# A change to a kernel

A Trainium2 kernel in raw Bass. Each change is traced through the code before it is run; then its result is given, and at the end why.

## The inputs

The reference program's inputs, by name, type and shape:

~~~text
x: float32 [128, 64, 128]
ctx_1024: float32 [128, 64, 128]
mask_BxS2_bf0: bool [128, 64]
L0_xattn_Wq: float32 [128, 1024]
L0_xattn_Wk: float32 [128, 1024]
L0_xattn_Wv: float32 [128, 1024]
L0_xattn_Wo: float32 [1024, 128]
L0_xattn_bo: float32 [128]
L0_ffn_ln_g: float32 [128]
L0_ffn_ln_b: float32 [128]
L0_ffn_rW: float32 [128, 8]
L0_ffn_rb: float32 [8]
L0_ffn_W1: float32 [8, 128, 256]
L0_ffn_b1: float32 [8, 256]
L0_ffn_W2: float32 [8, 256, 128]
L0_ffn_b2: float32 [8, 128]
~~~

## The kernel

This version passes the check below. Parts that the changes do not touch are left out, as marked.

~~~python
from contextlib import ExitStack
import concourse.bass as bass
from concourse import mybir
F32 = mybir.dt.float32
F32R = mybir.dt.float32r
BF16 = mybir.dt.bfloat16
U8 = mybir.dt.uint8
I32 = mybir.dt.int32
ALU = mybir.AluOpType
ACT = mybir.ActivationFunctionType
AX_X = mybir.AxisListType.X
P = 128
LN_EPS = 1e-5
NEG = -3.3895313892515355e38
TILE = 256
PAD_TOKEN = 20000.0
RING = 5
# ... lines 18 to 25 left out
ORDER_START = ["P2"] + [f"K{i}{a}" for i in (2, 3) for a in range(4)]
# ... lines 27 to 30 left out
def unit_owner(name):
    if name[0] == "K":
        return (0, 1) if name[2] == "0" else (1, 0)
    if name[0] == "V":
        return (2, 0)
    if name[0] == "P":
        return (2, 1)
    return {"T": (1, 0), "RZ": (1, 0), "RL": (0, 1), "RX": (0, 1)}[name if name[0] == "R" else "T"]
def total(order, who=None):
    return len(order) if who is None else sum(unit_owner(name)[who] for name in order)
class Group:
    def __init__(self, order, previous, base):
        self.order, self.previous, self.base = order, previous, base
# ... lines 44 to 47 left out
    def done(self, name, who=None):
        return self.count(who, self.order.index(name) + 1)
# ... lines 50 to 53 left out
        before = self.order[n] if n >= 0 else self.previous[n]
# ... lines 55 to 58 left out
    def bank(self, name):
        return (self.phase + self.order.index(name)) % RING
def xattn_ffn_kernel(nc, x, ctx_in, mask, Wq, Wk, Wv, Wo, bo, ln_g, ln_b, rW, rb, W1, b1, W2, b2, out):
    B, S, D = x.shape
    INNER = Wq.shape[1]
    DH = 64
    H = INNER // DH
    E, _, HF = W1.shape
    FC = HF // P
    NP = B * S // P
    GP = 4
    NG = NP // GP
    TG = GP * P
    NTOK = B * S
# ... lines 73 to 83 stand in the diff
            return es.enter_context(nc.sbuf_tensor(name, shape, dt))
        def sem(name):
            return es.enter_context(nc.semaphore(name))
        xs = sb("xs", [P, NP, D])
        c_in = sb("c_in", [P, GP, D])
        z = sb("z", [P, GP, D])
        SUB = 2 * P
        zT = [sb(f"zT{i}", [P, SUB]) for i in range(2)]
# ... lines 92 to 95 left out
        Nh = sb("Nh", [P, 2, H // 2, D], F32R)
        Nl = sb("Nl", [P, 2, H // 2, D], F32R)
        kf = sb("kf", [P, H, TG])
        kfs = [kf[:, 8 * i:8 * i + 8, :].rearrange("p h t -> p (h t)").rearrange("p (h t) -> p h t", t=2 * P)
               for i in range(2)]
        vf = [sb(f"vf{i}", [P, 2, H // 2, D]) for i in range(2)]
        pr = [sb(f"pr{i}", [P, H, S]) for i in range(2)]
        pT = sb("pT", [P, H // 2, P])
        mask_b = sb("mask_b", [P, NP, S], BF16)
        B1, B2 = FC * D, FC * D + FC
        experts = sb("experts", [P, E, 2 * HF + B2 + D])
        upper_b = sb("upper_b", [P, P], BF16)
        ones_b = sb("ones_b", [P, P], BF16)
        b2_parts = sb("b2_parts", [3, E, D], BF16)
# ... lines 110 to 118 stand in the diff
        vec_rows = sb("vec_rows", [E * FC + 2, P])
        vec_cols = sb("vec_cols", [P, E * FC + 2])
        b1c = vec_cols[:, 0:E * FC]
        gc = vec_cols[:, E * FC:E * FC + 1]
        bc = vec_cols[:, E * FC + 1:E * FC + 2]
        bc_wide = sb("bc_wide", [P, P])
        b1_sum = sb("b1_sum", [P, E * FC])
        rW_g = sb("rW_g", [P, E])
        rb_sum = sb("rb_sum", [P, E])
        rank = sb("rank", [P, E])
        region = sb("region", [P, E])
        half = sb("half", [P, 2 * GP])
# ... lines 131 to 144 left out
        wgt = sb("wgt", [P, 2, NP])
# ... lines 146 to 149 left out
        wq_s = kf[:, 0:2, :]
        wk_s = kf[:, 2:4, :]
# ... lines 152 to 160 stand in the diff
        cursor = [0]
        def part(*shape):
# ... lines 163 to 165 left out
            cols = flat[:, cursor[0]:cursor[0] + n]
# ... lines 167 to 194 left out
        tile_e_i = sb("tile_e_i", [P, NT], I32)
        next_i = sb("next_i", [P, E], I32)
# ... lines 197 to 202 stand in the diff
        ring = bank[0:RING]
        s_ps = bank[5:7]
        o_ps = bank[7]
# ... lines 206 to 215 stand in the diff
        sc_ps = sem("sc_ps")
        sm_st = sem("sm_st")
# ... lines 218 to 237 left out
        fold_ps, fold_ok = sem("fold_ps"), sem("fold_ok")
# ... lines 239 to 245 left out
        b2_ok = sem("b2_ok")
# ... lines 247 to 251 left out
        stored = sem("stored")
        block = es.enter_context(nc.Block())
# ... lines 254 to 259 stand in the diff
        start = Group(ORDER_START, None, lambda who: 0)
        tail = Group(ORDER_TAIL, ORDER_LAST,
                     lambda who: after_first(who) + total(ORDER, who) * (NG - 2) + total(ORDER_LAST, who))
        def group_of(g, first=False, last=False):
            if first:
                return Group(ORDER_FIRST, ORDER_START, lambda who: total(ORDER_START, who))
            return Group(ORDER_LAST if last else ORDER, ORDER,
                         lambda who: after_first(who) + total(ORDER, who) * (g - 1))
        @block.sync
# ... lines 269 to 279 stand in the diff
            sp.wait_ge(consts, CONSTS)
            sp.dma_start(slots[E * REGION:E * REGION + TILE, :].rearrange("(j p) c -> p j c", p=P),
                         pad_rows[:, :, :]).then_inc(pad_ok, 16)
            sp.wait_ge(st_ok, 9)
            sp.dma_start(xs[:, GP:2 * GP, :], x_t[:, GP:2 * GP, :]).then_inc(ld_x, 16)
            def load_next(gr, g, last=False):
                sp.wait_ge(unit, gr.done("P0"))
                sp.dma_start(c_in[:, :, :], c_t[:, bass.ds(g * GP + GP, GP), :]).then_inc(ld_c, 16)
                if not last:
                    sp.wait_ge(st_ok, 9 * g + 18)
                    sp.dma_start(xs[:, bass.ds(g * GP + 2 * GP, GP), :],
                                 x_t[:, bass.ds(g * GP + 2 * GP, GP), :]).then_inc(ld_x, 16)
# ... lines 292 to 324 left out
            with aligned_loop(mybir.EngineType.SP, 0, NG // 4 - 1) as gg:
                for buf in range(4):
                    g = 4 * gg + buf
                    sp.wait_ge(fin, FIN * g + FIN)
                    sp.dma_start(out_t[:, bass.ds(g * GP, GP), :], xs[:, bass.ds(g * GP, GP), :]).then_inc(stored, 16)
                    load_y(g + 4, buf)
            for g in range(NG - 4, NG):
                sp.wait_ge(fin, FIN * g + FIN)
                sp.dma_start(out_t[:, g * GP:g * GP + GP, :], xs[:, g * GP:g * GP + GP, :]).then_inc(stored, 16)
            sp.wait_ge(stored, 16 * NG)
# ... lines 335 to 343 stand in the diff
            pool.memset(group_step[:, :], float(2 * TG)).then_inc(consts, 1)
            pool.memset(pad_rows[:, :, :], 0.0).then_inc(consts, 1)
            for e in range(E):
                pool.memset(rank[:, e:e + 1], float(E - e)).then_inc(consts, 1)
                pool.memset(region[:, e:e + 1], float(REGION * e)).then_inc(consts, 1)
            pool.iota(zrow[:, :, D], pattern=[[1, GP]], base=0, channel_multiplier=2 * GP,
                      allow_small_or_imprecise_dtypes=True).then_inc(consts, 1)
            pool.iota(pad_ix[:, :, :], pattern=[[TILE, DEEP], [P, TILE // P]], base=2 * NTOK, channel_multiplier=1,
# ... lines 352 to 372 stand in the diff
                pool.tensor_tensor(idle_p[:, q:q + 1], half[:, 0:1], half[:, 0:1], ALU.mult).then_inc(idle_ok, 1)
            def deviations(m, n, dev):
                wide = m["rs"].shape[1]
                pool.tensor_tensor(m["rs"][:, :], m["ve"][:, :], half[:, 0:wide], ALU.pow).then_inc(dev, 1)
            def centre(m, src, dst, mid):
                pool.tensor_tensor(dst, src, m["mv"][:, :, 0].unsqueeze(2).to_broadcast([P, GP, D]),
                                   ALU.subtract).then_inc(mid, 1)
            def scaled(rs, src, dst, done):
                pool.tensor_tensor(dst, src, rs.unsqueeze(2).to_broadcast([P, GP, D]), ALU.mult).then_inc(done, GP)
            def prep(g, transposed=None, between=None, ahead=None):
                if transposed is not None:
                    pool.wait_ge(unit, transposed)
                rows = xs[:, bass.ds(g * GP, GP), :]
# ... lines 386 to 411 left out
            def x1_base(r):
# ... lines 413 to 416 left out
                pool.tensor_tensor(xs[:, bass.ds(r * GP, GP), :], xs[:, bass.ds(r * GP, GP), :], xp[:, :, :],
                                   ALU.add).then_inc(base_ok, 1)
            def send_rows(rows, ix, first, end):
                for q in range(first, end):
                    k, t = q // GP, q % GP
                    pool.indirect_dma_start(
                        out=slots, out_offset=bass.IndirectOffsetOnAxis(ap=ix[:, k, t:t + 1], axis=0),
                        in_=rows[:, t, :], in_offset=None).then_inc(sent, 16)
            def send_at(r, gr, name, q):
                pool.wait_ge(unit, gr.done(name))
                before_scatter(r, q)
                send_rows(zrow, slot_ix, q, q + 1)
            def send(r, rows=zrow, ix=slot_ix, upto=2 * GP):
                pool.wait_ge(zn_ok, GP * r + GP)
                if not (isinstance(r, int) and r == 0):
                    pool.wait_ge(tok_ok, r)
# ... lines 433 to 441 stand in the diff
            x1_base(0)
            send(0, upto=1)
            send_at(0, group_of(1), "V33", 1)
            send_at(0, group_of(2), "P0", 2)
            prep(3, group_of(2).done("P0"), between=lambda: send_at(0, group_of(2), "V00", 3),
# ... lines 447 to 484 left out
            pool.wait_ge(att_ps, 2 * NP)
# ... lines 486 to 488 left out
            for s in range(NT):
# ... lines 490 to 492 left out
                for j in range(TJ):
                    pool.indirect_dma_start(
                        out=mixed, out_offset=bass.IndirectOffsetOnAxis(ap=ix_i[buf][:, j:j + 1], axis=0),
# ... lines 496 to 509 stand in the diff
                act.activation(zT[par][:, :], ps[:, 0:SUB], ACT.Copy).then_inc(act_ev, 1)
                act.activation(cTh[par][:, :], ps[:, SUB:2 * SUB], ACT.Copy).then_inc(act_ev, 1)
            def key_unit(gr, name):
                act.wait_ge(unit, gr.done(name))
                u = 4 * (int(name[1]) % 2) + int(name[2])
# ... lines 515 to 534 stand in the diff
            def r_exp(r):
                act.wait_ge(lg_ok, r + 1)
                act.activation(rt[:, 1], rt[:, 0], ACT.Exp).then_inc(ex_ok, 1)
            def t_unit(gr, name, n, t):
# ... lines 539 to 546 stand in the diff
                if k == 0 and not (isinstance(n, int) and n < 2):
                    act.wait_ge(att_ps, 2 * n - 2)
                par_h, q4 = k // 2, k % 2
                for b in range(2):
                    act.activation(vf[par][64 * par_h:64 * par_h + 64, b, 4 * q4:4 * q4 + 4, :],
                                   ring[gr.bank(name)][64 * b:64 * b + 64, :].rearrange("p (j n) -> p j n", n=D),
                                   ACT.Copy).then_inc(act_ev, 1)
# ... lines 554 to 556 left out
                               ACT.Exp).then_inc(exped, 1)
            def group(g, first=False, last=False):
# ... lines 559 to 569 stand in the diff
                        t_unit(gr, f"T{i}0", n - 1, 0)
                    value_unit(gr, f"V{i}0", n, par)
# ... lines 572 to 581 left out
                    if keyed:
                        key_unit(gr, f"K{i}1")
                    value_unit(gr, f"V{i}2", n, par)
                    if keyed:
                        key_unit(gr, f"K{i}2")
                    if keyed and i % 2 == 1:
                        key_unit(gr, f"K{i}3")
                    value_unit(gr, f"V{i}3", n, par)
# ... lines 590 to 598 stand in the diff
                group(g)
            group(NG - 1, last=True)
            for t in range(2):
                t_unit(tail, f"T0{t}", NP - 1, t)
            r_unit(tail)
            r_exp(NG - 1)
            def hi_part(s, deep):
# ... lines 606 to 608 left out
                act.activation(z_hi[deep], bank[deep % 2][:, 0:TILE], ACT.Copy).then_inc(ch_hi, 1)
# ... lines 610 to 637 left out
            def scale_second(g, buf):
                act.wait_ge(yl[buf], 4 * (g - buf) + 16)
                for t in range(GP):
                    act.activation(y_in[buf][:, 1, t, :], y_in[buf][:, 1, t, :], ACT.Copy,
                                   scale=wgt[:, 1, bass.ds(g * GP + t, 1)]).then_inc(ysc, 1)
# ... lines 643 to 647 left out
        def _(pe):
            def split_product(ps, lh, ll, rh, rl):
# ... lines 650 to 684 stand in the diff
                    pe.wait_ge(dve_ev if before[0] else act_ev, before[1])
            def input_unit(gr, name, g, half):
                ring_free(gr, name)
                ps = ring[gr.bank(name)]
                pe.wait_ge(z_ok, GP * g + GP)
                for t in range(2):
                    pe.transpose(ps[:, t * P:(t + 1) * P], z[:, 2 * half + t, :], ident[:, :])
                pe.wait_ge(ld_c, 16 * g + 16)
# ... lines 693 to 734 left out
            def attend(n, par):
                if not (isinstance(n, int) and n == 0):
                    pe.wait_ge(att_ok, n)
                for t in range(2):
                    for j in range(4 * t, 4 * t + 4):
                        for b in range(2):
                            last = pe.matmul(o_ps[64 * b:64 * b + 64, 0:D], pT[:, j, 64 * b:64 * b + 64],
                                             vf[par][:, b, j, :], start=(j == 0), stop=(j == H // 2 - 1),
                                             skip_group_check=True)
                    last.then_inc(att_ps, 1)
            def scores(n, i):
                par, at = i // 2, P * (i % 2)
                heads = [s_ps[hf][:, :].rearrange("p (h s) -> p h s", s=S) for hf in range(2)]
                mrow = mask_b[:, n, :].unsqueeze(1).to_broadcast([P, 8, S])
# ... lines 749 to 762 stand in the diff
                toks = slice(P * (i % 2), P * (i % 2) + P)
                heads = (slice(None), k // 2, slice(4 * (k % 2), 4 * (k % 2) + 4), slice(None))
                split_product(ring[gr.bank(name)][:, :].rearrange("p (j n) -> p j n", n=D),
                              cTh[par][:, toks], cTl[par][:, toks], Nh[heads], Nl[heads]).then_inc(unit, 1)
            def key_unit(gr, name):
                ring_free(gr, name)
                u, par = 4 * (int(name[1]) % 2) + int(name[2]), 1 - int(name[1]) // 2
                for a in range(2):
                    last = split_product(ring[gr.bank(name)][:, SUB * a:SUB * (a + 1)], Ah[:, 2 * u + a, :],
                                         Al[:, 2 * u + a, :], cTh[par][:, :], cTl[par][:, :])
                last.then_inc(unit, 1)
            def group(g, first=False, last=False):
                gr, r = group_of(g, first, last), g - 1
                kept = start if first else group_of(0, True) if isinstance(g, int) and g == 1 else group_of(g - 1)
                for i in range(GP):
                    n, par = GP * g + i, i % 2
                    if f"P{i}" in gr.order:
                        input_unit(gr, f"P{i}", g + i // 2, 1 - i // 2)
                    if first and i == 0:
# ... lines 782 to 787 stand in the diff
                    keyed = not (last and i >= 2)
# ... lines 789 to 791 left out
                    if keyed:
                        if i % 2 == 0:
                            pe.wait_ge(dve_ev, gr.done(f"P{i}", 1))
                        key_unit(gr, f"K{i}0")
# ... lines 796 to 805 left out
                    if keyed:
                        key_unit(gr, f"K{i}2")
                    if not (first and i == 0):
                        pe.wait_ge(act_ev, gr.done(f"T{i}1", 0))
# ... lines 810 to 812 left out
                    if keyed and i % 2 == 1:
                        key_unit(gr, f"K{i}3")
# ... lines 815 to 827 stand in the diff
                group(g)
            group(NG - 1, last=True)
            for t in range(2):
                t_half(tail, f"T0{t}", NP - 1, 1, t)
            pe.wait_ge(act_ev, tail.done("T01", 0))
            attend(NP - 1, 1)
# ... lines 834 to 840 left out
            last.then_inc(fold_ps, 1)
# ... lines 842 to 886 left out
        def _(dve):
            def norm_stats(src, m, done, g):
                for t in range(GP):
                    dve.bn_stats(m["st"][:, t, :], src(t)).then_inc(done, 1)
                dve.wait_ge(done, 9 * g + 4)
                dve.memset(idle[:, :], 0.0)
                for t in range(GP):
                    dve.bn_aggr(m["mv"][:, t, :], m["st"][:, t, :]).then_inc(done, 1)
                dve.wait_ge(done, 9 * g + 8)
                dve.tensor_scalar(m["ve"][:, 0:GP], m["mv"][:, :, 1], LN_EPS, None, ALU.add).then_inc(done, 1)
            def twice_normed(r):
                dve.tensor_scalar(norm[1]["ve"][:, GP:2 * GP], norm[1]["mv"][:, :, 1], 1.0 + LN_EPS, LN_EPS * LN_EPS,
                                  ALU.mult, ALU.add).then_inc(s2_ok, 1)
# ... lines 900 to 962 stand in the diff
                                  ALU.subtract).then_inc(dve_ev, 1)
            def key_unit(gr, name):
                dve.wait_ge(unit, gr.done(name))
                u, par = 4 * (int(name[1]) % 2) + int(name[2]), 1 - int(name[1]) // 2
                dve.tensor_copy(kfs[par][:, 2 * u:2 * u + 2, :],
                                ring[gr.bank(name)].rearrange("p (h t) -> p h t", h=2)).then_inc(dve_ev, 1)
            def add_attention(n):
                dve.wait_ge(att_ps, 2 * n + 2)
                dve.tensor_tensor(xs[:, n, :], o_ps[:, 0:D], xs[:, n, :], ALU.add).then_inc(att_ok, 1)
            def shift_half(n, par, t):
                hs = slice(8 * t, 8 * t + 8)
                src = s_ps[t][:, :].rearrange("p (h s) -> p h s", s=S)
                dve.wait_ge(sc_ps, 2 * n + t + 1)
                dve.reduce_max(mx[:, par, hs], src, AX_X).then_inc(sm_st, 1)
# ... lines 977 to 1060 left out
            def group(g, first=False, last=False):
                gr, r = group_of(g, first, last), g - 1
                second = isinstance(g, int) and g == 1
                kept = group_of(0, True) if second else group_of(g - 1)
                for i in range(GP):
                    n, par = GP * g + i, i % 2
                    if not (first and i < 2):
                        if i == 2:
                            dve.wait_ge(bo_ok, g + 1)
# ... lines 1070 to 1075 stand in the diff
                        twice_normed(r)
                    if i == 2 and not first and not second:
# ... lines 1078 to 1080 left out
                    if i == 3 and not first:
                        route_a(gr, r, first=second)
                    if not (first and i < 2):
                        dve.wait_ge(unit, (gr if i else kept).done(f"T{i - 1 if i else 3}1"))
                    shift_half(n, par, 0)
                    shift_half(n, par, 1)
                    if f"K{i}0" in gr.order:
                        key_unit(gr, f"K{i}0")
                    if i == 3 and not first:
# ... lines 1090 to 1108 stand in the diff
                group(g)
            group(NG - 1, last=True)
            add_attention(NP - 2)
            add_attention(NP - 1)
            dve.wait_ge(att_ok, NP)
            norm_stats(lambda t: xs[:, (NG - 1) * GP + t, :], norm[1], s1_ok, NG - 1)
            twice_normed(NG - 1)
            dve.wait_ge(r1_ok, NG)
            for t in range(GP):
                dve.tensor_scalar(zlast[:, t, 0:D], xs[:, (NG - 1) * GP + t, :], norm[1]["mv"][:, t, 0:1],
                                  norm[1]["rs"][:, GP + t:GP + t + 1], ALU.subtract, ALU.mult).then_inc(zn_ok, 1)
# ... lines 1120 to 1147 left out
            step(dve.scalar_tensor_tensor(out=tile_row, in0=tile_e, scalar=float(REGION), in1=tile_st,
                                          op0=ALU.mult, op1=ALU.add))
            step(dve.tensor_copy(tile_row_i[:, :], tile_row))
            step(dve.tensor_scalar(tile_code, tile_e, -1.0, float(E), ALU.mult, ALU.add))
# ... lines 1152 to 1154 left out
            route_b(NG - 1)
            dve.wait_ge(fold_ps, 2)
# ... lines 1157 to 1163 stand in the diff
                src = experts[:, bass.ds(e, 1), :].rearrange("p a c -> p (a c)")
                if not isinstance(s, int) or s >= DEEP:
                    dve.wait_ge(dn_ps, s - DEEP + 1)
                dve.tensor_copy(w_r[deep], src[:, 0:2 * HF]).then_inc(wc_ok, 1)
                dve.tensor_copy(w_f[deep], src[:, 2 * HF:2 * HF + B2]).then_inc(wc_ok, 1)
                dve.tensor_copy(w_b[deep][:, :], b2_parts[:, bass.ds(e, 1), :].rearrange("p a d -> p (a d)")).then_inc(
                    wc_ok, 1)
            def lo_part(s, deep):
# ... lines 1172 to 1174 left out
                dve.tensor_tensor(z_lo[deep], bank[deep % 2][:, 0:TILE], z_hi[deep].bitcast(F32),
                                  ALU.subtract).then_inc(cl_lo, 1)
# ... lines 1177 to 1183 left out
            def places(s, deep):
# ... lines 1185 to 1202 left out
            def add_experts(g, buf):
# ... lines 1204 to 1211 left out
                base = xs[:, bass.ds(g * GP, GP), :]
# ... lines 1213 to 1238 left out
~~~

## The check

Each version is built for the chip and then run in the instruction-level simulator with its race detector on. The run must end, and the outputs must be finite and agree with the reference within bounds. A version can fail by a data race, a semaphore race, a deadlock, NaN or inf, wrong values, a read of memory that it has not written, or a refusal by the build. The simulator fills memory that was never written with NaN and refuses most reads of bytes that still belong to an earlier tile.

## Change 1, to the kernel above

~~~diff
--- before.py
+++ after.py
@@ -73,11 +73,12 @@
     REGION = NTOK + TILE
     NB_MAX = NTOK // TILE
     NT = 2 * NTOK // TILE + E
+    HS = S // 2
     assert S == 64 and D == P and H == 16 and E == 8 and FC == 2 and NG == 16 and NT % 8 == 0
     x_t = x.rearrange("(n two) s d -> (two s) n d", two=2)
     c_t = ctx_in.rearrange("(n two) s d -> (two s) n d", two=2)
     out_t = out.rearrange("(n two) s d -> (two s) n d", two=2)
-    CONSTS = 9 + 2 * E + 3 + 7
+    CONSTS = 8 + 2 * E + 3 + 4
     TAB_NEXT, TAB_ALL = 1, 19
     with ExitStack() as es:
         def sb(name, shape, dt=F32):
@@ -110,9 +111,9 @@
         not_first = sb("not_first", [3, 2])
         ident = sb("ident", [P, P])
         ident_b = sb("ident_b", [P, P], BF16)
+        turned_b = sb("turned_b", [P, P], BF16)
         causal = sb("causal", [P, P])
         causal_q = sb("causal_q", [P, S])
-        sel2 = sb("sel2", [2, P], BF16)
         bo_b = sb("bo_b", [P, D])
         rb_b = sb("rb_b", [P, E])
         rW_s = sb("rW_s", [P, E])
@@ -152,9 +153,8 @@
         wv_s = kf[:, 4:6, :]
         wo_s = kf[:, 6:8, :].rearrange("p a (j n) -> p (a j) n", n=D)
         wT = kf[:, 8:14, :].rearrange("p (w a) (j n) -> p w (a j) n", w=3, n=P)
-        mask_raw = es.enter_context(nc.sbuf_tensor("mask_raw", [2, NP, S], U8))
-        mask_row = vf[0][0:2, :, :, :].rearrange("p a j n -> p (a j n)").bitcast(BF16).rearrange(
-            "p (n s) -> p n s", s=S)
+        mask_all = sb("mask_all", [P, NP, S], U8)
+        warm_b = sb("warm_b", [P, 512], BF16)
         w1_raw = vf[1][:, :, :, :].rearrange("p a j n -> p (a j n)").rearrange("p (e f) -> p e f", f=HF)
         zlast = pr[0][:, :, :].rearrange("p h s -> p (h s)")[:, 0:GP * (D + 2)].rearrange("p (t c) -> p t c", t=GP)
         flat = kf[:, :, :].rearrange("p h t -> p (h t)")
@@ -197,6 +197,7 @@
         ix_i = [sb(f"ix_i{i}", [P, TJ], I32) for i in range(DEEP)]
         pad_ix = sb("pad_ix", [P, DEEP, TJ])
         k_tile = sb("k_tile", [P, NB_MAX])
+        mask_rows = nc.dram_tensor("mask_rows", [2, NP, S], U8, kind="Internal").ap()
         slots = nc.dram_tensor("slots", [REGION * E + TILE, D + 2], F32, kind="Internal").ap()
         mixed = nc.dram_tensor("mixed", [2 * B * S + DEEP * TILE, D], F32, kind="Internal").ap()
         bank = [es.enter_context(nc.psum_tensor(f"bank{i}", [P, 512], F32)) for i in range(8)]
@@ -206,10 +207,11 @@
         ld_w = [sem(f"ld_w{i}") for i in range(4)]
         ld_c = sem("ld_c")
         ld_m, ld_v, ld_e, ld_x, ld_b = (sem(n) for n in ("ld_m", "ld_v", "ld_e", "ld_x", "ld_b"))
-        consts, pro_t, pro_tc, pro_m, pro_h, pro_l = (
-            sem(n) for n in ("consts", "pro_t", "pro_tc", "pro_m", "pro_h", "pro_l"))
-        mrow_ok, mk_ps, mk_ok, cq_ok, vec_ps, vec_ok, w1_ok = (
-            sem(n) for n in ("mrow_ok", "mk_ps", "mk_ok", "cq_ok", "vec_ps", "vec_ok", "w1_ok"))
+        consts, id_ok, pro_t, pro_ta, pro_td, pro_m, pro_h, pro_l = (
+            sem(n) for n in ("consts", "id_ok", "pro_t", "pro_ta", "pro_td", "pro_m", "pro_h", "pro_l"))
+        e1_ok = sem("e1_ok")
+        warm_ok, mk_ok, cq_ok, vec_ps, vec_ok, w1_ok = (
+            sem(n) for n in ("warm_ok", "mk_ok", "cq_ok", "vec_ps", "vec_ok", "w1_ok"))
         unit = sem("unit")
         act_ev = sem("act_ev")
         dve_ev = sem("dve_ev")
@@ -254,6 +256,10 @@
         def aligned_loop(engine, first, end):
             return nc.Fori(first, end, engines=[engine], head_slot={engine: 0})
         ROUTE = 23
+        T_BANK = (0, 1, 2, 3, 5, 6)
+        F_BANK = (4, 5, 6, 7, 7, 5, 6, 7)
+        def quarter(k):
+            return slice(4 * (k // 2 % 2), 4 * (k // 2 % 2) + 4)
         FIN = GP + 1
         def after_first(who):
             return total(ORDER_START, who) + total(ORDER_FIRST, who)
@@ -269,11 +275,11 @@
         def _(sp):
             sp.dma_start(wq_s, Wq.rearrange("d (a n) -> d a n", a=2)).then_inc(ld_w[0], 16)
             sp.dma_start(wk_s, Wk.rearrange("d (a n) -> d a n", a=2)).then_inc(ld_w[1], 16)
+            sp.dma_start(xs[:, 0:GP, :], x_t[:, 0:GP, :]).then_inc(ld_x, 16)
+            sp.dma_start(c_in[:, :, :], c_t[:, 0:GP, :]).then_inc(ld_c, 16)
             sp.dma_start(wv_s, Wv.rearrange("d (a n) -> d a n", a=2)).then_inc(ld_w[2], 16)
             sp.dma_start(wo_s, Wo.rearrange("(j p) n -> p j n", p=P)).then_inc(ld_w[3], 16)
-            sp.dma_start(xs[:, 0:GP, :], x_t[:, 0:GP, :]).then_inc(ld_x, 16)
-            sp.dma_start(c_in[:, :, :], c_t[:, 0:GP, :]).then_inc(ld_c, 16)
-            sp.dma_start(w1_raw, W1.rearrange("e d f -> d e f")).then_inc(ld_e, 16)
+            sp.dma_start(experts[:, :, 0:HF], W1.rearrange("e d f -> d e f")).then_inc(ld_e, 16)
             for e in range(E):
                 sp.dma_start(experts[:, e, 2 * HF:2 * HF + FC * D].rearrange("p (c n) -> p c n", n=D),
                              W2[e].rearrange("(c p) n -> p c n", p=P)).then_inc(ld_e, 16)
@@ -335,9 +341,11 @@
         @block.gpsimd
         def _(pool):
             pool.memset(ident[:, :], 0.0).then_inc(consts, 1)
+            pool.wait_ge(consts, 1)
+            pool.affine_select(out=ident[:, :], in_=ident[:, :], compare_op=ALU.not_equal, fill=1.0,
+                               base=0, pattern=[[-1, P]], channel_multiplier=1).then_inc(id_ok, 1)
             pool.memset(ident_b[:, :], 0.0).then_inc(consts, 1)
             pool.memset(causal[:, :], 0.0).then_inc(consts, 1)
-            pool.memset(sel2[:, :], 1.0).then_inc(consts, 1)
             pool.memset(half[:, :], -0.5).then_inc(consts, 1)
             pool.memset(upper_b[:, :], 1.0).then_inc(consts, 1)
             pool.memset(ones_b[:, :], 1.0).then_inc(consts, 1)
@@ -352,21 +360,14 @@
                       allow_small_or_imprecise_dtypes=True).then_inc(consts, 1)
             pool.iota(k_tile[:, :], pattern=[[TILE, NB_MAX]], base=0, channel_multiplier=0,
                       allow_small_or_imprecise_dtypes=True).then_inc(consts, 1)
-            pool.wait_ge(consts, CONSTS - 7)
+            pool.wait_ge(consts, CONSTS - 4)
             pool.memset(pad_rows[:, :, D:D + 1], PAD_TOKEN).then_inc(consts, 1)
             pool.affine_select(out=upper_b[:, :], in_=upper_b[:, :], compare_op=ALU.is_gt, fill=0.0,
                                base=0, pattern=[[1, P]], channel_multiplier=-1).then_inc(consts, 1)
-            pool.affine_select(out=ident[:, :], in_=ident[:, :], compare_op=ALU.not_equal, fill=1.0,
-                               base=0, pattern=[[-1, P]], channel_multiplier=1).then_inc(consts, 1)
             pool.affine_select(out=ident_b[:, :], in_=ident_b[:, :], compare_op=ALU.not_equal, fill=1.0,
                                base=0, pattern=[[-1, P]], channel_multiplier=1).then_inc(consts, 1)
             pool.affine_select(out=causal[:, :], in_=causal[:, :], compare_op=ALU.is_ge, fill=NEG,
                                base=0, pattern=[[-1, P]], channel_multiplier=1).then_inc(consts, 1)
-            pool.affine_select(out=sel2[:, :], in_=sel2[:, :], compare_op=ALU.is_ge, fill=0.0,
-                               base=0, pattern=[[1, P]], channel_multiplier=-S).then_inc(consts, 1)
-            pool.wait_ge(consts, CONSTS - 1)
-            pool.affine_select(out=sel2[:, :], in_=sel2[:, :], compare_op=ALU.is_ge, fill=0.0,
-                               base=S - 1, pattern=[[-1, P]], channel_multiplier=S).then_inc(consts, 1)
             def before_scatter(r, q=0):
                 if not (isinstance(r, int) and r == 0):
                     pool.wait_ge(idle_ok, 2 * GP * (r - 1) + q + 1)
@@ -433,9 +434,19 @@
                 pool.wait_ge(ix_ok, r + 1)
                 before_scatter(r)
                 send_rows(rows, ix, 0, upto)
+            def split_w1():
+                pool.wait_ge(ld_e, 16 * (E + 1))
+                pool.wait_ge(vec_ok, 1)
+                high, low = experts[:, :, 0:HF], experts[:, :, HF:2 * HF]
+                pool.tensor_scalar(low, high, gc, None, ALU.mult).then_inc(e1_ok, 1)
+                pool.wait_ge(e1_ok, 1)
+                pool.tensor_copy(high.bitcast(F32R), low).then_inc(e1_ok, 1)
+                pool.wait_ge(e1_ok, 2)
+                pool.tensor_tensor(low.bitcast(F32R), low, high, ALU.subtract).then_inc(e1_ok, 1)
             pool.wait_ge(ld_v, 16 * 7)
             prep(0)
             prep(1, group_of(0, True).done("P0"))
+            split_w1()
             prep(2, group_of(1).done("P0"))
             x1_centre(0, first=True)
             z2_rows(0, first=True)
@@ -496,14 +507,18 @@
                         in_=y_sb[buf][:, j, :], in_offset=None).then_inc(out_s[buf], 16)
         @block.scalar
         def _(act):
-            act.dma_start(mask_raw[:, :, :], mask.rearrange("(n two) s -> two n s", two=2)).then_inc(ld_m, 16)
+            act.dma_start(mask_rows, mask.rearrange("(n two) s -> two n s", two=2)).then_inc(ld_m, 16)
             act.dma_start(vec_rows[0:E * FC, :], b1.rearrange("e (c p) -> (e c) p", p=P)).then_inc(ld_v, 16)
             act.dma_start(vec_rows[E * FC:E * FC + 1, :], ln_g.rearrange("(a d) -> a d", a=1)).then_inc(ld_v, 16)
             act.dma_start(vec_rows[E * FC + 1:E * FC + 2, :], ln_b.rearrange("(a d) -> a d", a=1)).then_inc(ld_v, 16)
             act.dma_start(bo_b[:, :], bo.rearrange("(a d) -> a d", a=1).to_broadcast([P, D])).then_inc(ld_v, 16)
             act.dma_start(rb_b[:, :], rb.rearrange("(a d) -> a d", a=1).to_broadcast([P, E])).then_inc(ld_v, 16)
             act.dma_start(rW_s[:, :], rW).then_inc(ld_v, 16)
-            act.dma_start(experts[:, :, 2 * HF + B2:], b2.rearrange("(a e) d -> a e d", a=1).to_broadcast([P, E, D])).then_inc(ld_v, 16)
+            act.dma_start(experts[0:3, :, 2 * HF + B2:], b2.rearrange("(a e) d -> a e d", a=1).to_broadcast([3, E, D])).then_inc(ld_v, 16)
+            act.wait_ge(ld_m, 16)
+            for two in range(2):
+                act.dma_start(mask_all[64 * two:64 * two + 64, :, :],
+                              mask_rows[two:two + 1, :, :].to_broadcast([S, NP, S])).then_inc(ld_m, 16)
             def input_unit(gr, name, par):
                 act.wait_ge(unit, gr.done(name))
                 ps = ring[gr.bank(name)]
@@ -515,20 +530,23 @@
                 par = 1 - int(name[1]) // 2
                 act.activation(kfs[par][:, 2 * u:2 * u + 2, :],
                                ring[gr.bank(name)].rearrange("p (h t) -> p h t", h=2), ACT.Copy).then_inc(act_ev, 1)
-            for k in range(3):
+            def turned(k):
                 act.wait_ge(pro_t, k + 1)
                 act.activation(wT[:, k // 2, 4 * (k % 2):4 * (k % 2) + 4, :],
-                               bank[k].rearrange("p (j n) -> p j n", n=P), ACT.Copy).then_inc(pro_tc, 1)
+                               bank[T_BANK[k]].rearrange("p (j n) -> p j n", n=P), ACT.Copy).then_inc(pro_ta, 1)
             Ap = Ah[:, :, :].rearrange("p (q two) d -> p two q d", two=2)
-            for k in range(8):
+            def folded(k):
                 act.wait_ge(pro_m, k + 1)
-                src = bank[k].rearrange("p (j n) -> p j n", n=D)
+                src = bank[F_BANK[k]].rearrange("p (j n) -> p j n", n=D)
                 if k < 4:
-                    act.activation(Ap[:, k // 2, 4 * (k % 2):4 * (k % 2) + 4, :], src, ACT.Copy,
-                                   scale=DH ** -0.5).then_inc(pro_h, 1)
+                    act.activation(Ap[:, k % 2, quarter(k), :], src, ACT.Copy, scale=DH ** -0.5).then_inc(pro_h, 1)
                 else:
-                    act.activation(Nh[:, (k - 4) // 2, 4 * (k % 2):4 * (k % 2) + 4, :], src,
-                                   ACT.Copy).then_inc(pro_h, 1)
+                    act.activation(Nh[:, k % 2, quarter(k), :], src, ACT.Copy).then_inc(pro_h, 1)
+            for k in range(3):
+                turned(k)
+            for k in range(4):
+                folded(k)
+            turned(4)
             def r_unit(gr):
                 act.wait_ge(unit, gr.done("RZ"))
                 act.activation(z2T[:, :], ring[gr.bank("RZ")][:, :], ACT.Copy).then_inc(act_ev, 1)
@@ -539,8 +557,9 @@
                 act.wait_ge(unit, gr.done(name))
                 if not (isinstance(n, int) and n == 0):
                     act.wait_ge(att_ps, 2 * n + t - 1)
-                act.activation(pT[:, 4 * t:4 * t + 4, :], ring[gr.bank(name)].rearrange("p (j n) -> p j n", n=P),
-                               ACT.Copy).then_inc(act_ev, 1)
+                src = ring[gr.bank(name)].rearrange("p (jb x q) -> p jb x q", x=2, q=HS)
+                dst = pT[:, 4 * t:4 * t + 4, :].rearrange("p j (b x q) -> p (j b) x q", b=2, x=2)
+                act.activation(dst, src[:, :, ::-1, :] if t else src, ACT.Copy).then_inc(act_ev, 1)
             def value_unit(gr, name, n, par):
                 act.wait_ge(unit, gr.done(name))
                 k = int(name[2])
@@ -559,11 +578,6 @@
                 gr, r = group_of(g, first, last), g - 1
                 for i in range(GP):
                     n, par = GP * g + i, i % 2
-                    if first and i < 2:
-                        if i == 0:
-                            act.wait_ge(mk_ps, 8)
-                        else:
-                            act.wait_ge(w1_ok, 5)
                     if i % 2 == 0 and not (last and i == 2):
                         input_unit(gr, f"P{i}", 1 - i // 2)
                     if not (first and i == 0):
@@ -590,9 +604,15 @@
                     if keyed and i % 2 == 0:
                         key_unit(gr, f"K{i}3")
             input_unit(start, "P2", 0)
-            for name in ORDER_START[1:]:
-                if unit_owner(name)[0]:
-                    key_unit(start, name)
+            key_unit(start, "K21")
+            folded(4)
+            folded(5)
+            key_unit(start, "K22")
+            key_unit(start, "K23")
+            folded(6)
+            folded(7)
+            for k in range(1, 4):
+                key_unit(start, f"K3{k}")
             group(0, first=True)
             group(1)
             with aligned_loop(mybir.EngineType.Activation, 2, NG - 1) as g:
@@ -650,35 +670,39 @@
                 pe.matmul(ps, lh, rh, start=True, stop=False)
                 pe.matmul(ps, lh, rl, start=False, stop=False)
                 return pe.matmul(ps, ll, rh, start=False, stop=True)
-            pe.wait_ge(consts, CONSTS)
-            for k in range(6):
+            def turn(k):
                 w = (wq_s, wk_s, wv_s)[k // 2]
                 pe.wait_ge(ld_w[k // 2], 16)
                 for j in range(4):
-                    last = pe.transpose(bank[k][:, j * P:(j + 1) * P], w[:, k % 2, j * P:(j + 1) * P], ident[:, :])
+                    last = pe.transpose(bank[T_BANK[k]][:, j * P:(j + 1) * P], w[:, k % 2, j * P:(j + 1) * P],
+                                        ident[:, :])
                 last.then_inc(pro_t, 1)
-            pe.wait_ge(pro_tc, 6)
-            pe.wait_ge(ld_w[3], 16)
-            for k in range(8):
-                hp, q4 = (k // 2) % 2, k % 2
-                rows = slice(64 * hp, 64 * hp + 64)
-                if k == 4:
-                    pe.wait_ge(ld_v, 16 * 7)
-                    pe.transpose(bank[7][:, 0:E * FC + 2], vec_rows[:, :],
-                                 ident[0:E * FC + 2, 0:E * FC + 2]).then_inc(vec_ps, 1)
-                if k == 7:
-                    pe.wait_ge(vec_ok, 1)
+            def fold(k):
                 for q in range(4):
-                    j = 4 * q4 + q
-                    lhs = wT[rows, 1, j, :] if k < 4 else wT[rows, 2, j, :]
-                    rhs = wT[rows, 0, j, :] if k < 4 else wo_s[rows, j, :]
-                    last = pe.matmul(bank[k][:, q * D:(q + 1) * D], lhs, rhs, start=True, stop=True)
-                last.then_inc(pro_m, 1)
-            pe.wait_ge(mrow_ok, 2)
-            for k in range(8):
-                pe.wait_ge(pro_l, k + 1)
-                pe.matmul(bank[k][:, :].rearrange("p (n s) -> p n s", s=S), sel2[:, :],
-                          mask_row[:, 8 * k:8 * k + 8, :], start=True, stop=True).then_inc(mk_ps, 1)
+                    for half in range(2):
+                        j = quarter(k).start + q
+                        rows = slice(64 * half, 64 * half + 64)
+                        lhs = wT[rows, 1 if k < 4 else 2, j, :]
+                        rhs = wT[rows, 0, j, :] if k < 4 else wo_s[rows, j, :]
+                        last = pe.matmul(bank[F_BANK[k + half]][:, q * D:(q + 1) * D], lhs, rhs, start=True, stop=True)
+                        if q == 3:
+                            last.then_inc(pro_m, 1)
+            def warm(times):
+                for _ in range(times):
+                    pe.matmul(bank[7][:, :], warm_b[:, 0:P], warm_b[:, :], start=True, stop=True)
+            pe.wait_ge(warm_ok, 1)
+            warm(9)
+            pe.wait_ge(id_ok, 1)
+            for k in range(4):
+                turn(k)
+            warm(2)
+            pe.wait_ge(pro_ta, 3)
+            pe.wait_ge(pro_td, 1)
+            for k in (0, 2):
+                fold(k)
+            for k in range(4, 6):
+                pe.wait_ge(pro_l, k - 2)
+                turn(k)
             def ring_free(gr, name):
                 before = gr.freed(name)
                 if before is not None:
@@ -749,14 +773,22 @@
                 for hf in range(2):
                     if not (isinstance(n, int) and n == 0):
                         pe.wait_ge(shifted, 2 * n + hf - 1)
-                    pe.matmul(heads[hf], ident_b[:, :], mrow, start=True, stop=False, skip_group_check=True)
+                    pe.matmul(heads[hf], (ident_b, turned_b)[hf][:, :], mrow, start=True, stop=False,
+                              skip_group_check=True)
+                def block_product(hf, b, late_q, late_k):
+                    place, q, k = 64 * b + HS * (late_q ^ hf), at + 64 * b + HS * late_q, at + 64 * b + HS * late_k
+                    return pe.matmul(heads[hf][place:place + HS, :, HS * late_k:HS * late_k + HS],
+                                     zT[par][:, q:q + HS], kfs[par][:, 8 * hf:8 * hf + 8, k:k + HS],
+                                     start=False, stop=True, skip_group_check=True)
                 for hf in range(2):
                     for b in range(2):
-                        cols = slice(at + 64 * b, at + 64 * b + 64)
-                        last = pe.matmul(heads[hf][64 * b:64 * b + 64], zT[par][:, cols],
-                                         kfs[par][:, 8 * hf:8 * hf + 8, cols],
-                                         start=False, stop=True, skip_group_check=True)
-                    last.then_inc(sc_ps, 1)
+                        for late_q in range(2):
+                            block_product(hf, b, late_q, 0)
+                for b in range(2):
+                    for hf in range(2):
+                        last = block_product(hf, b, 1, 1)
+                        if b == 1:
+                            last.then_inc(sc_ps, 1)
             def value_unit(gr, name, i):
                 ring_free(gr, name)
                 k, par = int(name[2]), i // 2
@@ -782,6 +814,10 @@
                         pe.wait_ge(fold_ok, 1)
                     if i % 2 == 0:
                         keys = kept if i == 0 else gr
+                        if i == 0:
+                            if first:
+                                pe.wait_ge(cq_ok, 4)
+                            pe.wait_ge(mk_ok, g + 1)
                         pe.wait_ge(act_ev, keys.done("K33" if i == 0 else "K13", 0))
                         pe.wait_ge(dve_ev, keys.done("K30" if i == 0 else "K10", 1))
                     scores(n, i)
@@ -815,13 +851,29 @@
                     value_unit(gr, f"V{i}3", i)
                     if keyed and i % 2 == 0:
                         key_unit(gr, f"K{i}3")
-            pe.wait_ge(mk_ok, 8)
             input_unit(start, "P2", 0, 0)
+            pe.wait_ge(ld_v, 16 * 7)
+            pe.wait_ge(pro_l, 4)
+            pe.transpose(bank[7][:, 0:E * FC + 2], vec_rows[:, :],
+                         ident[0:E * FC + 2, 0:E * FC + 2]).then_inc(vec_ps, 1)
+            pe.wait_ge(act_ev, start.done("P2", 0))
+            pe.wait_ge(dve_ev, start.done("P2", 1))
+            pe.wait_ge(ld_w[3], 16)
+            pe.wait_ge(pro_ta, 4)
+            pe.wait_ge(pro_td, 2)
+            for k in range(2):
+                key_unit(start, f"K2{k}")
+            pe.wait_ge(vec_ok, 1)
+            fold(4)
+            for k in range(2, 4):
+                key_unit(start, f"K2{k}")
+            pe.wait_ge(pro_l, 5)
+            fold(6)
+            for k in range(4):
+                key_unit(start, f"K3{k}")
             pe.wait_ge(vec_ok, 2)
-            pe.matmul(bank[6][:, 0:E], bc_wide[:, :], rW_s[:, :], start=True, stop=True).then_inc(fold_ps, 1)
-            pe.wait_ge(dve_ev, start.done("P2", 1))
-            for name in ORDER_START[1:]:
-                key_unit(start, name)
+            pe.wait_ge(pro_l, 8)
+            pe.matmul(bank[7][:, 0:E], bc_wide[:, :], rW_s[:, :], start=True, stop=True).then_inc(fold_ps, 1)
             group(0, first=True)
             group(1)
             with aligned_loop(mybir.EngineType.PE, 2, NG - 1) as g:
@@ -900,63 +952,45 @@
             def prep_stats(g):
                 dve.wait_ge(ld_x, 16 * g + 16)
                 norm_stats(lambda t: xs[:, g * GP + t, :], norm[0], st_ok, g)
-            for k in range(3, 6):
+            def turned(k):
                 dve.wait_ge(pro_t, k + 1)
                 dve.tensor_copy(wT[:, k // 2, 4 * (k % 2):4 * (k % 2) + 4, :],
-                                bank[k].rearrange("p (j n) -> p j n", n=P)).then_inc(pro_tc, 1)
-            def split_w1(k):
+                                bank[T_BANK[k]].rearrange("p (j n) -> p j n", n=P)).then_inc(pro_td, 1)
+            def split_b2(k):
+                b2 = experts[0:3, :, 2 * HF + B2:]
                 if k == 0:
-                    dve.wait_ge(ld_e, 16 * (E + 1))
-                    dve.tensor_scalar(w1_raw, w1_raw, gc, None, ALU.mult).then_inc(w1_ok, 1)
-                elif k == 1:
-                    dve.wait_ge(w1_ok, 3)
-                    dve.tensor_copy(experts[:, :, 0:HF].bitcast(F32R), w1_raw).then_inc(w1_ok, 1)
+                    dve.tensor_scalar(not_first[:, :], upper_b[0:3, 1:3], 1.0, None, ALU.subtract).then_inc(b2_ok, 1)
+                elif k % 2 == 1:
+                    dve.wait_ge(b2_ok, k)
+                    dve.tensor_copy(b2_parts[:, :, :], b2).then_inc(b2_ok, 1)
                 else:
-                    dve.wait_ge(w1_ok, 4)
-                    dve.tensor_tensor(experts[:, :, HF:2 * HF].bitcast(F32R), w1_raw, experts[:, :, 0:HF],
-                                      ALU.subtract).then_inc(w1_ok, 1)
-            def split_b2():
-                dve.tensor_scalar(not_first[:, :], upper_b[0:3, 1:3], 1.0, None, ALU.subtract).then_inc(b2_ok, 1)
-                b2 = experts[0:3, :, 2 * HF + B2:]
-                for k in range(2):
-                    dve.tensor_copy(b2_parts[:, :, :], b2).then_inc(b2_ok, 1)
-                    dve.wait_ge(b2_ok, 2 * k + 2)
-                    dve.scalar_tensor_tensor(out=b2, in0=b2_parts[:, :, :], scalar=not_first[:, k:k + 1], in1=b2,
-                                             op0=ALU.mult, op1=ALU.add).then_inc(b2_ok, 1)
-                    dve.wait_ge(b2_ok, 2 * k + 3)
-                dve.tensor_copy(b2_parts[:, :, :], b2).then_inc(b2_ok, 1)
-            prep_stats(0)
-            dve.wait_ge(ld_m, 16)
-            for k in range(2):
-                dve.tensor_scalar(mask_row[:, 32 * k:32 * k + 32, :], mask_raw[:, 32 * k:32 * k + 32, :], NEG, None,
-                                  ALU.mult).then_inc(mrow_ok, 1)
-            dve.wait_ge(consts, CONSTS)
-            for b in range(2):
-                dve.tensor_copy(causal_q[64 * b:64 * b + 64, :],
-                                causal[64 * b:64 * b + 64, 64 * b:64 * b + 64]).then_inc(cq_ok, 1)
+                    dve.wait_ge(b2_ok, k)
+                    dve.scalar_tensor_tensor(out=b2, in0=b2_parts[:, :, :], scalar=not_first[:, k // 2 - 1:k // 2],
+                                             in1=b2, op0=ALU.mult, op1=ALU.add).then_inc(b2_ok, 1)
             Ahp = Ah[:, :, :].rearrange("p (q two) d -> p two q d", two=2)
             Alp = Al[:, :, :].rearrange("p (q two) d -> p two q d", two=2)
-            for k in range(8):
+            def folded(k):
                 dve.wait_ge(pro_h, k + 1)
-                src = bank[k].rearrange("p (j n) -> p j n", n=D)
-                js = slice(4 * (k % 2), 4 * (k % 2) + 4)
+                src = bank[F_BANK[k]].rearrange("p (j n) -> p j n", n=D)
+                js = quarter(k)
                 if k < 4:
-                    dve.scalar_tensor_tensor(out=Alp[:, k // 2, js, :], in0=src, scalar=DH ** -0.5,
-                                             in1=Ahp[:, k // 2, js, :].bitcast(F32), op0=ALU.mult,
+                    dve.scalar_tensor_tensor(out=Alp[:, k % 2, js, :], in0=src, scalar=DH ** -0.5,
+                                             in1=Ahp[:, k % 2, js, :].bitcast(F32), op0=ALU.mult,
                                              op1=ALU.subtract).then_inc(pro_l, 1)
                 else:
-                    dve.tensor_tensor(Nl[:, (k - 4) // 2, js, :], src, Nh[:, (k - 4) // 2, js, :].bitcast(F32),
+                    dve.tensor_tensor(Nl[:, k % 2, js, :], src, Nh[:, k % 2, js, :].bitcast(F32),
                                       ALU.subtract).then_inc(pro_l, 1)
-                if k == 3:
-                    dve.wait_ge(vec_ps, 1)
-                    dve.tensor_copy(vec_cols[:, :], bank[7][:, 0:E * FC + 2]).then_inc(vec_ok, 1)
-                    dve.wait_ge(vec_ok, 1)
-                    dve.tensor_copy(bc_wide[:, :], bc.to_broadcast([P, P])).then_inc(vec_ok, 1)
-            dve.wait_ge(cq_ok, 2)
-            for k in range(8):
-                dve.wait_ge(mk_ps, k + 1)
-                dve.tensor_tensor(mask_b[:, 8 * k:8 * k + 8, :], bank[k].rearrange("p (n s) -> p n s", s=S),
-                                  causal_q[:, :].unsqueeze(1).to_broadcast([P, 8, S]), ALU.min).then_inc(mk_ok, 1)
+            dve.memset(warm_b[:, :], 0.5).then_inc(warm_ok, 1)
+            turned(3)
+            prep_stats(0)
+            for k in range(4):
+                folded(k)
+            turned(5)
+            def masks(g):
+                pairs = bass.ds(g * GP, GP)
+                dve.scalar_tensor_tensor(out=mask_b[:, pairs, :], in0=mask_all[:, pairs, :], scalar=NEG,
+                                         in1=causal_q[:, :].unsqueeze(1).to_broadcast([P, GP, S]), op0=ALU.mult,
+                                         op1=ALU.min).then_inc(mk_ok, 1)
             def input_unit(gr, name, par):
                 dve.wait_ge(act_ev, gr.done(name, 0))
                 dve.tensor_tensor(cTl[par][:, :], ring[gr.bank(name)][:, SUB:2 * SUB], cTh[par][:, :].bitcast(F32),
@@ -1070,6 +1104,8 @@
                         add_attention(n - 2)
                     if i == 0 and not last:
                         prep_stats(g + 1)
+                        if not first:
+                            masks(g + 1)
                     if i == 1 and not first:
                         dve.wait_ge(att_ok, GP * g)
                         norm_stats(lambda t: xs[:, r * GP + t, :], norm[1], s1_ok, r)
@@ -1090,19 +1126,38 @@
                         route_c(gr, r)
                     normalize_half(n, par, 0)
                     normalize_half(n, par, 1)
-                    if first and i == 0:
-                        for k in range(3):
-                            split_w1(k)
-                        dve.wait_ge(ld_v, 16 * 7)
-                        split_b2()
+                    if first:
+                        if i == 0:
+                            dve.wait_ge(ld_v, 16 * 7)
+                            split_b2(0)
+                        split_b2(i + 1)
+                    if second and i == 0:
+                        split_b2(5)
             input_unit(start, "P2", 0)
+            dve.wait_ge(vec_ps, 1)
+            dve.tensor_copy(vec_cols[:, :], bank[7][:, 0:E * FC + 2]).then_inc(vec_ok, 1)
+            dve.wait_ge(vec_ok, 1)
+            dve.tensor_copy(bc_wide[:, :], bc.to_broadcast([P, P])).then_inc(vec_ok, 1)
+            key_unit(start, "K20")
+            for k in range(4, 8):
+                folded(k)
+            dve.wait_ge(consts, CONSTS)
+            for b in range(2):
+                dve.tensor_copy(causal_q[64 * b:64 * b + 64, :],
+                                causal[64 * b:64 * b + 64, 64 * b:64 * b + 64]).then_inc(cq_ok, 1)
+            for x in range(2):
+                places = turned_b[:, :].rearrange("p (b x q) -> p b x q", b=2, x=2)[:, :, x, :]
+                dve.tensor_copy(places, ident_b[:, :].rearrange("p (b x q) -> p b x q", b=2, x=2)[:, :, 1 - x, :]
+                                ).then_inc(cq_ok, 1)
+            dve.wait_ge(cq_ok, 4)
+            dve.wait_ge(ld_m, 48)
+            masks(0)
+            masks(1)
+            key_unit(start, "K30")
             dve.wait_ge(fold_ps, 1)
-            dve.tensor_tensor(rb_sum[:, :], bank[6][:, 0:E], rb_b[:, :], ALU.add).then_inc(fold_ok, 1)
+            dve.tensor_tensor(rb_sum[:, :], bank[7][:, 0:E], rb_b[:, :], ALU.add).then_inc(fold_ok, 1)
             dve.tensor_scalar(rW_g[:, :], rW_s[:, :], gc, None, ALU.mult).then_inc(w1_ok, 1)
             dve.tensor_copy(next_slot[:, :], region[:, :]).then_inc(w1_ok, 1)
-            for name in ORDER_START[1:]:
-                if unit_owner(name)[1]:
-                    key_unit(start, name)
             group(0, first=True)
             group(1)
             with aligned_loop(mybir.EngineType.DVE, 2, NG - 1) as g:
@@ -1157,7 +1212,8 @@
             dve.tensor_tensor(experts[:, :, 2 * HF + B1:2 * HF + B2],
                               bank[6][:, 0:E * FC].rearrange("p (e c) -> p e c", c=FC),
                               b1c.rearrange("p (e c) -> p e c", c=FC), ALU.add).then_inc(w1_ok, 1)
-            dve.wait_ge(w1_ok, 6)
+            dve.wait_ge(w1_ok, 3)
+            dve.wait_ge(e1_ok, 3)
             dve.wait_ge(b2_ok, 6)
             def weights(s, deep):
                 e = dve.value_load(tile_e_i[0:1, bass.ds(s, 1)], min_val=0, max_val=E - 1)
~~~

### Trace

1. Hunks in order.
 - Constants: `HS` = 32; `CONSTS` becomes 8+2E+3+4.
 - Buffers: `turned_b`, `mask_all`, `warm_b` and DRAM `mask_rows` arrive; `sel2`, `mask_raw`, `mask_row` go.
 - Semaphores: `id_ok`, `pro_ta`, `pro_td`, `e1_ok`, `warm_ok` arrive; `pro_tc`, `mrow_ok`, `mk_ps` go.
 - Bank tables: `T_BANK`, `F_BANK`, `quarter`.
 - SP: x and c load earlier; W1 goes straight into `experts`.
 - Pool: early `ident`, new `split_w1`.
 - Act: mask through DRAM, b2 on 3 partitions, `turned`/`folded`, a reversed copy in `t_unit`, two waits dropped, start order interleaved.
 - PE: `turn`, `fold`, `warm`, 32-row score blocks, new start order, `mk_ok`/`cq_ok` waits.
 - DVE: `split_b2` in steps, `masks(g)`, `turned_b`, new start order, tail counts.

2. `consts`. First-phase memsets: ident, ident_b, causal, half, upper_b, ones_b, group_step, pad_rows = 8, plus 2E, plus 3 iotas. Second phase: pad column, upper_b, ident_b, causal = 4. `CONSTS - 4` matches. `pool.wait_ge(consts, 1)` can be met only by the first memset. PE lost its `CONSTS` wait; it needs `ident` (`id_ok`), and `ident_b` comes through `cq_ok` 4, which DVE raises after `CONSTS`. Closed.

3. Banks 0 to 7 in the prologue. Turns 0..3 fill 0,1,2,3; warm writes 7, which nobody reads. `fold(0)` writes 4 and 5, `fold(2)` writes 6 and 7, after `pro_ta` 3 and `pro_td` 1. `turn(4)` into bank 5 waits `pro_l` 2 (fold 1 read by Act, then DVE); `turn(5)` into bank 6 waits `pro_l` 3. The vector transpose into 7 waits `pro_l` 4. `fold(4)` writes 7 after `vec_ok` 1 and 5 after `pro_ta` 4. `fold(6)` writes 6 after `pro_td` 2 and 7 after `pro_l` 5. The final `bc_wide` product in 7 waits `pro_l` 8. Each reuse has its reader awaited. Act and DVE read one bank in turn, by `pro_h`.

4. Does `pro_m` mark the right bank? At q=3 the half-0 matmul increments first, then half 1. The Trainium skill's TensorE page states that matmuls complete in program order, so count k+1 covers bank `F_BANK[k]`. `Ap[:, k % 2, quarter(k)]` gives k=0: two=0, pairs 0..3; k=3: two=1, pairs 4..7, matching rows `64*half` and j. For N, k=4..7 does likewise.

5. Ring banks and `kf` aliasing in the start group. Taking the ring phase as 0, since the constructor is left out, P2 is bank 0 and K20..K23 banks 1..4. Bank 4 was read by fold 0 (`pro_l` 4). Evacuations write `kfs[0]` 512 floats per u: K20..K23 hit kf rows 0..3 (wq, wk), K30/K31 rows 4,5 (wv), K32/K33 rows 6,7 (wo). Last wv read: `turn(5)`; last wo read: `fold(6)`. PE issues both before K30, and each evacuation waits on `unit`. wT lies in rows 8..13, under `kfs[1]`, first written by the first group's K0x, later still.

6. Can the start order lock up? PE: P2, vec, K20, K21, (`vec_ok`), fold 4, K22, K23, (`pro_l` 5), fold 6, K30..K33, (`pro_l` 8), bc. Act: P2, K21, folded 4, 5, K22, K23, folded 6, 7, K31..K33. DVE: P2, vec copy, bc_wide, K20, folded 4..7, masks, K30, `fold_ps`. `pro_l` 5 needs `pro_h` 5, which needs `pro_m` 5 from fold 4, already issued. K31 needs DVE's K20. z for P2 needs `prep_stats(0)`, placed before DVE's folds and waiting only on `ld_x`. No cycle.

7. Mask path. DRAM copy gives `ld_m` 16; Act waits, then two broadcasts; DVE waits 48. `masks`: 0/1 times NEG, min with `causal_q`, into bf16, the same values as before. `mk_ok`: 2 after start; g=1 gives 3; g=14 gives 16. PE awaits g+1: 1, 2, ..., 16. Supply meets each wait one group early, and `mask_b` slices are disjoint.

8. Scores. The mask matmul opens the whole bank (`start=True`); blocks then add with `start=False`. Output quadrants begin at 0, 32, 64, 96. Omitted: early queries by late keys, where the mask is already NEG, and NEG plus a normal score rounds to NEG in fp32. For hf=1 query half late_q lands at half late_q^1; `turned_b` column (b,x,q) equals identity column (b,1-x,q), so the mask row moves with it. `sc_ps`: order b0hf0, b0hf1, b1hf0 (+1), b1hf1 (+1), so odd counts finish bank 5, even ones bank 6.

9. Is the swap undone? Max, exp and normalisation are per row. The transposed columns are (j b x q); `src[:, :, ::-1, :]` for t=1 swaps x and writes `pT` in natural order. Dims are 8×2×32 beside the partition, four in all. (j b) merges: strides 128 and 64. A negative step on the free axis stays inside the bank. Whether the slicing helper takes `::-1` is not printed; the hardware form is a plain step.

10. `split_w1`. `ld_e` 144 and `vec_ok` 1 precede; low = high·g, high = rounded low, low = low − high, with `e1_ok` waits between. The Trainium skill's GPSIMD page warns that consecutive Pool instructions need a wait if cores cross; here partitions stay put and waits exist anyway. It follows `prep(1)`, whose wait on P0 of the first group does not need W1. Tail: `w1_ok` is rW_g, next_slot, b1 = 3; `e1_ok` 3 guards DVE. PE's tail fold in left-out lines is reached long after, through `z_ok` of group 2, later in Pool's queue.

11. Removed Act waits. `mk_ps` 8 protected `mask_row` in `vf[0]`, `w1_ok` 5 protected `w1_raw` in `vf[1]`. Neither region is used in the prologue now.

12. b2: steps 0,1 at i=0, 2, 3, 4 at i=1..3, 5 in group 1: waits 1..5 each meet the previous increment, total 6. `not_first` columns 0 and 1 for k=2, 4. Only partitions 0..2 are loaded, and only those are read; `ld_v` remains 7 DMAs.

13. Space: `warm_b` adds 1 KiB, `turned_b` replaces `sel2`, `mask_all` replaces `mask_raw` at 4096 bytes. Growth is 1 KiB; the total cannot be formed.

14. Weighing: no fault was found. The riskiest new access is the hf=1 half swap, closed by `turned_b` with the reversed copy in `t_unit`; next, wo overwritten by K32, closed by `fold(6)` preceding it on PE. The residue is the left-out tail waits and the `::-1` slice. The forecast is a pass.

Verdict before the run: it passes the check (chance of passing: 83 in 100).

### Result

The version passed the check. It also gave the right result on a Trainium2 chip.

## Why change 1 passed

A near version read memory that it had not written, or went out of bounds:

~~~text
RuntimeError: Attempt to read data for sbuf tensor turned_b (id: 33) accessed memory that's uninitialized
~~~

From that version to this one:

~~~diff
--- before.py
+++ after.py
@@ -816,4 +816,6 @@
                         keys = kept if i == 0 else gr
                         if i == 0:
+                            if first:
+                                pe.wait_ge(cq_ok, 4)
                             pe.wait_ge(mk_ok, g + 1)
                         pe.wait_ge(act_ev, keys.done("K33" if i == 0 else "K13", 0))
@@ -1144,5 +1146,9 @@
                 dve.tensor_copy(causal_q[64 * b:64 * b + 64, :],
                                 causal[64 * b:64 * b + 64, 64 * b:64 * b + 64]).then_inc(cq_ok, 1)
-            dve.wait_ge(cq_ok, 2)
+            for x in range(2):
+                places = turned_b[:, :].rearrange("p (b x q) -> p b x q", b=2, x=2)[:, :, x, :]
+                dve.tensor_copy(places, ident_b[:, :].rearrange("p (b x q) -> p b x q", b=2, x=2)[:, :, 1 - x, :]
+                                ).then_inc(cq_ok, 1)
+            dve.wait_ge(cq_ok, 4)
             dve.wait_ge(ld_m, 48)
             masks(0)
~~~

The place most easily broken is the stationary operand of the second mask product, `(ident_b, turned_b)[hf]`. With `hf` = 1 the PE reads all of `turned_b`, a new buffer that no memset fills. Two DVE copies, `x` = 0 and 1, write it from `ident_b`. Their `places` take columns 0..31 with 64..95, then 32..63 with 96..127, so all 128 columns are written.

DVE first passes `dve.wait_ge(consts, CONSTS)`, so `ident_b` is finished. The copies raise `cq_ok` from 2 to 4. DVE waits for 4 before `masks(0)`, and the first group's PE passes `pe.wait_ge(cq_ok, 4)` and then `mk_ok` 1 before `scores`. The DVE wait followed by `mk_ok` 1 already gives the order; the PE wait states it directly.

The near version lacks both copies, and no other printed line writes `turned_b`. Its message names `turned_b` as uninitialized, which matches. The message does not name the reading instruction; the `hf` = 1 mask product is likely, as the only printed reader. The deciding rule comes from the check and the message: bytes must be written before they are read. A version with the copies but without the PE wait: not run.

The trace in hindsight. The forecast was right. Steps 8 and 9 decided it: the swap through `turned_b` and its undoing in `t_unit`. Step 2 reached `cq_ok` 4 for `ident_b`, but no step traced who writes `turned_b` before its first read, the near version's fault.

Step 5 is false in "Bank 4 was read by fold 0": `fold(0)` writes bank 4, and Act and DVE `folded(0)` read it. Step 6 is false in "waiting only on `ld_x`": `norm_stats` also waits `st_ok` 4 and 8, met by DVE's own increments.

Step 5 guessed the ring phase as 0; step 10 placed PE's tail fold in left-out lines. The result settles that the build accepts `::-1` and that space suffices.

To carry over. When a change gives a matmul a new constant operand, find the instructions that write every column of that buffer under its own name, and the semaphore count that the PE reaches only after them.
